# A change to a kernel

A Trainium2 kernel in raw Bass. Each change is traced through the code before it is run; then its result is given, and at the end why.

## The inputs

From the reference program:

~~~python
kernel_name = 'mk_hybrid_d1_jaxref_r8_8ed3bf'
~~~

The reference program's inputs, by name, type and shape:

~~~text
L0_attn_a_hidden_tokens: float32 [2, 2048, 128]
L0_attn_a_W_in: float32 [128, 644]
L0_attn_a_conv_w: float32 [384, 4]
L0_attn_a_conv_b: float32 [384]
L0_attn_a_dt_bias: float32 [4]
L0_attn_a_A_log: float32 [4]
L0_attn_a_D_param: float32 [4]
L0_attn_a_norm_w: float32 [256]
L0_attn_a_W_out: float32 [256, 128]
L0_attn_a_rms_w: float32 [128]
L0_attn_a_mlp_w1: float32 [128, 512]
L0_attn_a_mlp_b1: float32 [512]
L0_attn_a_mlp_w2: float32 [512, 128]
L0_attn_a_mlp_b2: float32 [128]
L0_attn_b_W1: float32 [64, 128]
L0_attn_b_b1: float32 [128]
L0_attn_b_W2: float32 [128, 128]
L0_attn_b_b2: float32 [128]
L0_ffn_weight: float32 [128, 128]
L0_ffn_bias: float32 [128]
~~~

## The kernel

This version passes the check below. Parts that the changes do not touch are left out, as marked.

~~~python
from contextlib import ExitStack
import numpy as np
import concourse.bass as bass
from concourse import mybir
F32 = mybir.dt.float32
I32 = mybir.dt.int32
ALU = mybir.AluOpType
ACT = mybir.ActivationFunctionType
AX_X = mybir.AxisListType.X
P = 128
B, T, D = 2, 2048, 128
C = T // P
S = T // P
# ... lines 14 to 26 left out
def run_steps(eng, count, body):
    body(0, 0)
    body(1, 1)
    with eng.Fori(1, count // 2 - 1) as pair:
# ... lines 31 to 38 left out
class Order:
    def __init__(self, eng, sem):
        self.eng, self.sem, self.value = eng, sem, 0
    def add(self, ins):
        ins.then_inc(self.sem, 1)
        self.value = self.value + 1
    def wait(self, but=0):
        self.eng.wait_ge(self.sem, self.value - but)
    def then(self, ins):
        self.add(ins)
        self.wait()
    def steps(self, count, body):
        start, per = self.value, [None]
        def one(i, u):
# ... lines 53 to 55 left out
            if isinstance(i, int):
                n = self.value - before
                if per[0] is None:
                    per[0] = n
                assert per[0] == n
        run_steps(self.eng, count, one)
        self.value = start + per[0] * count
def build(nc, x, w_in, conv_w, conv_b, dt_bias, a_log, d_param, norm_w, w_out, rms_w, mlp_w1, mlp_b1,
          mlp_w2, mlp_b2, f_w1, f_b1, f_w2, f_b2, q_w, q_b, masks, dft, idft, pos, out):
    ctx = ExitStack()
    with ctx:
# ... lines 67 to 97 left out
        Z = view(reg_zt, 0, "p (k r c) -> p k r c", k=S, r=2, c=B * D)
        TZ = view(reg_xt, 0, "p (k r c) -> p k r c", k=S, r=2, c=B * D)
# ... lines 100 to 122 left out
        XD4 = view(reg_xt, 4096, "p (u n) -> p u n", u=2, n=512)
        QV = view(reg_xt, 5120, "p (u n) -> p u n", u=2, n=512)
        QM = view(reg_xt, 6144, "p (u n) -> p u n", u=2, n=512)
        XQ = view(reg_xt, 7168, "p (u n) -> p u n", u=2, n=512)
# ... lines 127 to 175 left out
        flags = sb("flags", [P, 2])
        qs = sb("qs", [P, 2, 2, 16])
# ... lines 178 to 184 left out
        fs_ready, to_turn, turned = sem("fs_ready"), sem("to_turn"), sem("turned")
# ... lines 186 to 214 left out
        v_ready = [sem(f"v{n}_ready") for n in range(2)]
        q_ready = [sem(f"q{n}_ready") for n in range(2)]
        qt_psum = [sem(f"q{n}t_psum") for n in range(2)]
# ... lines 218 to 221 left out
        n3_ready, s1_psum, z_ready, fft_dve, fft_pool, s1i_psum, x3_ready = (
            sem(n) for n in ("n3_ready", "s1_psum", "z_ready", "fft_dve", "fft_pool", "s1i_psum", "x3_ready"))
# ... lines 224 to 226 left out
        def _(sp):
            def row(dst, src):
                return sp.dma_start(dst, src.rearrange("(o n) -> o n", o=1).broadcast_to((P, src.shape[0])))
            for dst, src in ((POS, pos), (FW1[:, :], f_w1), (FB1[:, :], f_b1.rearrange("(p o) -> p o", o=1)),
                             (FW2[:, :], f_w2)):
                sp.dma_start(dst, src).then_inc(ld_filter, 16)
# ... lines 233 to 241 left out
            sp.dma_start(G, dft.rearrange("p (s r k) -> p s r k", s=S, r=2)).then_inc(ld_g0, 16)
            row(ALB[:, :], a_log).then_inc(ld_params, 16)
            row(DPB[:, :], d_param).then_inc(ld_params, 16)
            sp.dma_start(NW[:, :], norm_w.rearrange("(m p) -> p m", p=P), allow_slow_non_contiguous=True).then_inc(ld_params, 16)
            sp.dma_start(WO[:, :, :], w_out.rearrange("(m p) n -> p m n", p=P)).then_inc(ld_params, 16)
            sp.dma_start(RW[:, :], rms_w.rearrange("(p o) -> p o", o=1)).then_inc(ld_params, 16)
            sp.dma_start(W1[:, :], mlp_w1).then_inc(ld_params, 16)
            sp.dma_start(B1[:, :], mlp_b1.rearrange("(m p) -> p m", p=P), allow_slow_non_contiguous=True).then_inc(ld_params, 16)
            sp.dma_start(W2[:, :, :], mlp_w2.rearrange("(m p) n -> p m n", p=P)).then_inc(ld_params, 16)
            row(B2[:, :], mlp_b2).then_inc(ld_params, 16)
            sp.dma_start(QW[:, :], q_w).then_inc(ld_params, 16)
            row(QB[:, :], q_b).then_inc(ld_params, 16)
            sp.wait_ge(ln1_ready, 1)
            for b in range(B):
                sp.dma_start(ln_dram[b].rearrange("c p n -> p c n"), LNN[:, :, b, :]).then_inc(ln_stored, 16)
            sp.wait_ge(ln_stored, 16 * B)
            for b in range(B):
                sp.dma_start(LNP[:, :, b, :],
                             ln_dram[b].rearrange("c p n -> (c p) n").rearrange("(p s) n -> p s n", s=S))\
                    .then_inc(ld_ln, 16)
            sp.wait_ge(fs_ready, 1)
            for b in range(B):
                sp.dma_start(XP[:, :, b, :], x[b].rearrange("(p s) d -> p s d", s=S)).then_inc(ld_xp, 16)
            for i in range(C):
                sp.wait_ge(mo_ready, i + 1)
                for b in range(B):
                    sp.dma_start(MP[i * (P // S):(i + 1) * (P // S), :, b, :],
                                 MO[:, i % 2, b, :]).then_inc(mo_stored[i % 2], 16)
            for b in range(B):
                sp.dma_start(X2[:, :, b, :], x[b].rearrange("(p s) d -> p s d", s=S)).then_inc(ld_x2, 16)
            for u in range(2):
                sp.wait_ge(mo_stored[u], 16 * B * C // 2)
            sp.dma_start(G, dft.rearrange("p (s r k) -> p s r k", s=S, r=2)).then_inc(ld_g, 16)
            sp.dma_start(GI, idft.rearrange("p (s r k) -> p s r k", s=S, r=2)).then_inc(ld_gi, 16)
            out_v = out.rearrange("b (p i s) d -> i b p s d", i=S // 2, s=2)
            def store_out(i, u):
                sp.wait_ge(ffn_done[1], i + 1)
                for b in range(B):
                    sp.dma_start(out_v[i, b, :, :, :],
                                 YO[:, u, :].rearrange("p (s b d) -> p s b d", s=2, b=B)[:, :, b, :])\
                        .then_inc(stored[u], 16)
# ... lines 283 to 301 stand in the diff
        TURNED = [(k, s0) for k in range(1, 4) for s0 in range(1, 4)]
# ... lines 303 to 311 stand in the diff
            else:
                for n, (k, s0) in enumerate(TURNED):
                    order.add(eng.tensor_scalar(tmp[:, n, :, c0:c1], z[:, 4 * k + s0, :, c0:c1],
                                                twiddle(k, s0, sg)[1], None, ALU.mult))
                order.wait()
                if not fused:
                    for k, s0 in TURNED:
                        a = z[:, 4 * k + s0, :, c0:c1]
                        order.add(eng.tensor_scalar(a, a, twiddle(k, s0, sg)[0], None, ALU.mult))
                    order.wait()
            for n, (k, s0) in enumerate(TURNED):
                cs = twiddle(k, s0, sg)[0]
                if helped:
                    eng.wait_ge(turned, before + n + 1)
                for r, op in ((0, ALU.add), (1, ALU.subtract)):
                    a, t = z[:, 4 * k + s0, r, c0:c1], tmp[:, n, 1 - r, c0:c1]
                    if fused:
                        order.add(eng.scalar_tensor_tensor(out=a, in0=a, scalar=cs, in1=t, op0=ALU.mult, op1=op))
                    else:
# ... lines 331 to 337 stand in the diff
            for b in range(B):
                lo, hi = max(c0, b * D), min(c1, (b + 1) * D)
                if lo < hi:
                    parts.append((slice(lo, hi), slice(lo - b * D, hi - b * D)))
            for c, f in parts:
                order.add(eng.tensor_tensor(tmp[:, :, 0, c], a[:, :, 1, c], FS[:, :, 1, f], ALU.mult))
                order.add(eng.tensor_tensor(tmp[:, :, 1, c], a[:, :, 0, c], FS[:, :, 1, f], ALU.mult))
            order.wait()
            for c, f in parts:
                for r in range(2):
                    order.add(eng.tensor_tensor(a[:, :, r, c], a[:, :, r, c], FS[:, :, 0, f], ALU.mult))
            order.wait()
            for c, f in parts:
                order.add(eng.tensor_tensor(dst[:, :, 0, c], a[:, :, 0, c], tmp[:, :, 0, c], ALU.subtract))
                order.add(eng.tensor_tensor(dst[:, :, 1, c], a[:, :, 1, c], tmp[:, :, 1, c], ALU.add))
            order.wait()
        X_SPLIT = B * D - POOL_COLS
        TILES = S // 2
        def stage_of(i, lag):
            return i - lag if 0 <= i - lag < TILES else None
        def rows4(i):
            return reg_xp[:, :].rearrange("p (i k d) -> p i k d", k=4, d=D)[:, i, :, :]
        def inverse_bank(s):
            return bank[s if s < S // 2 else 4 + s % 4]
        def blocks_of(a):
            return a.rearrange("p (n k) -> p n k", k=BLK)
        def wide_blocks(a):
            return a.unsqueeze(2).broadcast_to((P, a.shape[1], BLK))
        @block.gpsimd
        def _(pool):
            order = Order(pool, pool_order)
            def own_instruction():
                pool.wait_ge(consts_ready, 2)
            pool.memset(ONES[:, :], 1.0).then_inc(consts_ready, 1)
            pool.memset(HS[:, :, :], 0.0).then_inc(consts_ready, 1)
            pool.memset(UT[:, 0, :, 0:3], 0.0).then_inc(hist0_ready, 1)
            pool.wait_ge(zf_ready, S // 2)
            dft16(order, ZF, TF, FS, 1, (0, D), False)
            pool.memset(flags[:, 0:1], 0.0).then_inc(fs_ready, 1)
            pool.wait_ge(ld_proj, 16 * N_PROJ)
# ... lines 378 to 423 left out
                    stage(i + 2, u)
            run_steps(pool, C, scan)
            gate(C - 1, 1)
            def h_tail_step(i, u):
                own_instruction()
                pool.wait_ge(h_scaled, i + 1)
                pool.tensor_tensor(MP[:, i + S // 2, :, 0:D], MP[:, i + S // 2, :, 0:D], XP[:, i + S // 2, :, :],
                                   ALU.add).then_inc(h_tail, 1)
            run_steps(pool, S // 2, h_tail_step)
            pool.wait_ge(ld_x2, 16 * B)
            def mlp_residual(j):
                rt = RT[:, j % 2].rearrange("p (s b) d -> p s b d", b=B)
                if 2 * j < S // 2:
                    pool.wait_ge(h_rows, 2 * j + 2)
                else:
                    pool.wait_ge(h_tail, 2 * j + 2 - S // 2)
                if j >= 2:
                    pool.wait_ge(x1_ready, j - 1)
                order.then(pool.tensor_tensor(rt, X2[:, 2 * j:2 * j + 2], MP[:, 2 * j:2 * j + 2, :, 0:D], ALU.add))
                pool.tensor_tensor(RT[:, j % 2], RT[:, j % 2], B2[:, :].unsqueeze(1).broadcast_to((P, 4, D)),
                                   ALU.add).then_inc(rt_ready, 1)
            def quantised(j, n):
                u = j % 2
                pool.wait_ge(v_ready[n], j + 1)
                if j >= 2:
                    pool.wait_ge(qt_psum[n], j - 1)
                order.then(pool.tensor_tensor(QV[:, u, :], QV[:, u, :], QM[:, u, :], ALU.subtract))
                pool.tensor_tensor(blocks_of(XQ[:, u, :]), blocks_of(QV[:, u, :]), wide_blocks(qs[:, u, 0, :]),
                                   ALU.mult).then_inc(q_ready[n], 1)
            def ffn_residual(j, n):
                if j >= 2:
                    pool.wait_ge(ffn_done[n], j - 1)
                pool.tensor_tensor(RQ[:, j % 2, :].rearrange("p (k d) -> p k d", d=D), rows4(j),
                                   QB[:, :].unsqueeze(1).broadcast_to((P, 4, D)), ALU.add).then_inc(res_ready[n], 1)
            for i in range(TILES + 1):
                m, x, q = (stage_of(i, lag) for lag in (0, 1, 2))
                if m is not None:
                    mlp_residual(m)
                if q is not None:
                    quantised(q, 0)
# ... lines 464 to 479 stand in the diff
        def _(dve):
            order = Order(dve, dve_order)
            var_all, ST_all = var, ST
            def rsqrt(v, y, t=st_t[0], beside=lambda k: None):
                order.then(dve.tensor_scalar(t[:, :].bitcast(I32), v[:, :].bitcast(I32), 1, None,
                                             ALU.logical_shift_right))
                order.then(dve.tensor_scalar(y[:, :].bitcast(I32), t[:, :].bitcast(I32), -1.0,
                                             float(0x5f3759df), ALU.mult, ALU.add))
                for _ in range(3):
                    order.add(dve.tensor_tensor(t[:, :], y[:, :], y[:, :], ALU.mult))
                    beside(_)
                    order.wait()
                    order.then(dve.scalar_tensor_tensor(out=t[:, :], in0=t[:, :], scalar=-0.5, in1=v[:, :],
                                                        op0=ALU.mult, op1=ALU.mult))
                    order.then(dve.scalar_tensor_tensor(out=y[:, :], in0=t[:, :], scalar=1.5, in1=y[:, :],
                                                        op0=ALU.add, op1=ALU.mult))
            def moments(m, squares=False, cols=slice(0, 32)):
                a, b, c = (t[:, cols] for t in st_t)
                m, var, ST = m[:, cols], var_all[:, cols], ST_all[:, cols, :]
                order.add(dve.tensor_tensor(a[:, :], ST[:, :, 1], ST[:, :, 4], ALU.add))
                order.add(dve.tensor_tensor(b[:, :], ST[:, :, 1], ST[:, :, 4], ALU.subtract))
                order.then(dve.tensor_tensor(c[:, :], ST[:, :, 2], ST[:, :, 5], ALU.add))
                order.add(dve.tensor_scalar(m[:, :], a[:, :], 0.5, None, ALU.mult))
                order.add(dve.tensor_scalar(c[:, :], c[:, :], 1.0 / D, EPS, ALU.mult, ALU.add))
                order.then(dve.scalar_tensor_tensor(out=b[:, :], in0=b[:, :], scalar=0.25, in1=b[:, :],
                                                    op0=ALU.mult, op1=ALU.mult))
                order.then(dve.tensor_tensor(var[:, :], b[:, :], c[:, :], ALU.add))
                if squares:
                    order.then(dve.tensor_tensor(b[:, :], m[:, :], m[:, :], ALU.mult))
                    order.then(dve.tensor_tensor(var[:, :], var[:, :], b[:, :], ALU.add))
            def quantise(src, v, m, sc, inv, beside=lambda k: None):
                def then(k, ins):
                    order.add(ins)
                    done = order.value
                    beside(k)
                    dve.wait_ge(dve_order, done)
                then(0, dve.tensor_reduce(sc, blocks_of(src), AX_X, ALU.max, apply_absolute_value=True))
                then(1, dve.tensor_scalar(sc, sc, 1.0 / 7.5, 1e-30, ALU.mult, ALU.max))
                then(2, dve.reciprocal(inv, sc))
                then(3, dve.tensor_tensor(blocks_of(v), blocks_of(src), wide_blocks(inv), ALU.mult))
                then(4, dve.tensor_scalar(m.bitcast(I32), v.bitcast(I32), 0x7f800000, None, ALU.bitwise_and))
                then(5, dve.tensor_scalar(m, m, 1.0, 1.5 * 2.0 ** 20, ALU.max, ALU.mult))
                return dve.tensor_tensor(v, v, m, ALU.add)
# ... lines 523 to 532 left out
            order.wait()
            dve.wait_ge(ld_proj, 16 * N_PROJ)
            for k in range(TAPS):
                ins = dve.tensor_tensor(WC[:, k, :], WI[:, 2 * DIN:2 * DIN + 2 * NS], CWB[:, :, k], ALU.mult)
# ... lines 537 to 550 left out
            def conv(i, u):
# ... lines 552 to 560 left out
                for k in range(1, TAPS):
                    for m in range(2):
                        order.wait(1)
                        ins = dve.scalar_tensor_tensor(out=XC[:, u, m], in0=raw(m, k), scalar=CW[:, m, k:k + 1],
# ... lines 565 to 588 left out
            order.then(quantise(QW[:, :], SQ[:, 0, 0:P], SQ[:, 0, P:], qs[:, 0, 0, 0:NB], qs[:, 0, 1, 0:NB]))
            order.then(dve.tensor_tensor(SQ[:, 0, 0:P], SQ[:, 0, 0:P], SQ[:, 0, P:], ALU.subtract))
            dve.tensor_tensor(blocks_of(QW[:, :]), blocks_of(SQ[:, 0, 0:P]), wide_blocks(qs[:, 0, 0, 0:NB]),
                              ALU.mult).then_inc(wq_ready, 1)
            dve.wait_ge(dt_log, 1)
            order.then(dve.scalar_tensor_tensor(out=DT[:, :, :, :], in0=DTR[:, :, :, :], scalar=0.0,
# ... lines 595 to 605 left out
            def operands(i, u):
# ... lines 607 to 616 left out
                for b in range(B):
                    dve.wait_ge(exp_ready, 2 * i + b + 1)
                    ins = dve.tensor_tensor(MT[:, u, b], ES[:, u, b], GM[:, b, :].unsqueeze(1).broadcast_to((P, NH, P)),
                                            ALU.mult)
                ins.then_inc(operands_ready, 1)
            def results(i, u):
# ... lines 623 to 632 left out
                for b in range(B):
                    ins = dve.tensor_tensor(YN[:, u, b], bank[7 - 2 * b][:, 0:256].rearrange("p (h d) -> p h d", d=HD),
# ... lines 635 to 652 left out
            order.then(dve.tensor_scalar(var[:, :], MP[:, :, :, D:D + 1].rearrange("p s b o -> p (s b o)"),
                                         1.0 / DIN, EPS, ALU.mult, ALU.add))
            rsqrt(var, rgate)
            dve.memset(flags[:, 1:2], 0.0).then_inc(rgate_ready, 1)
# ... lines 657 to 661 left out
            def h_step(i, u):
                for b in range(B):
                    ins = dve.scalar_tensor_tensor(out=MP[:, i, b, 0:D], in0=MP[:, i, b, 0:D],
                                                   scalar=col(rgate, i, b), in1=XP[:, i, b, :],
                                                   op0=ALU.mult, op1=ALU.add)
                ins.then_inc(h_rows, 1)
                if reused(i, 1):
                    dve.wait_ge(h_rows, i)
                    row_stats(MP, i - 1)
            run_steps(dve, S // 2, h_step)
            dve.wait_ge(h_rows, S // 2)
            order.then(row_stats(MP, S // 2 - 1))
            moments(mean, squares=True, cols=slice(0, S))
            def tail_stats(s):
                dve.wait_ge(h_tail, s - S // 2 + 1)
                order.add(row_stats(MP, s))
            rsqrt(var[:, 0:S], rstd[:, 0:S], st_t[0][:, 0:S], lambda k: tail_stats(S // 2 + k))
            def hn(j, k):
                if k == 0 and j >= 2:
                    dve.wait_ge(hnt_psum, j - 1)
                ins = dve.tensor_scalar(HN[:, j % 2, k, :], MP[:, 2 * j + k // B, k % B, 0:D],
                                        rstd[:, 4 * j + k:4 * j + k + 1], None, ALU.mult)
                if k == 3:
                    ins.then_inc(hn_ready, 1)
            def mlp_out(j):
                dve.wait_ge(down_ready, j + 1)
                dve.wait_ge(rt_ready, j + 1)
                dve.tensor_tensor(rows4(j), bank[3][:, :].rearrange("p (k d) -> p k d", d=D), RT[:, j % 2], ALU.add)\
                    .then_inc(x1_ready, 1)
            def ffn_out(j):
                dve.wait_ge(ffn_psum[0], j + 1)
                dve.wait_ge(res_ready[0], j + 1)
                dve.tensor_tensor(rows4(j), bank[5][:, :].rearrange("p (k d) -> p k d", d=D),
                                  RQ[:, j % 2, :].rearrange("p (k d) -> p k d", d=D), ALU.add)\
                    .then_inc(ffn_done[0], 1)
            def row_moments(j, done, at, rows):
                dve.wait_ge(done, j + 1)
                for k in rows:
                    ins = dve.bn_stats(ST[:, at + k, :], rows4(j)[:, k, :])
                order.add(ins)
            def quant(j, n, beside=lambda k: None):
                u = j % 2
# ... lines 704 to 711 stand in the diff
            for s in range(S // 2 + 3, S):
                tail_stats(s)
            order.wait()
            moments(mean, squares=True, cols=slice(S, 2 * S))
            rsqrt(var[:, S:], rstd[:, S:], st_t[0][:, S:])
            for i in range(TILES + 3):
                nxt, x, q, f = (stage_of(i, lag) for lag in (-2, 1, 2, 3))
                def beside(k):
                    if x is not None:
                        if k == 0:
                            mlp_out(x)
                        if k in (1, 2):
                            row_moments(x, x1_ready, 0, (2 * k - 2, 2 * k - 1))
                    if f is not None:
                        if k == 3:
                            ffn_out(f)
                        if k in (4, 5):
                            row_moments(f, ffn_done[0], 4, (2 * k - 8, 2 * k - 7))
                if q is not None and q < TILES - 1:
                    quant(q, 0, beside)
                else:
                    for k in range(6):
                        beside(k)
                def hn_beside(k):
                    if nxt is not None:
                        hn(nxt, k)
                if x is None and f is None:
                    for k in range(4):
                        hn_beside(k)
                    continue
                order.wait()
                cols = slice(0 if x is not None else 4, 8 if f is not None else 4)
                nm, rs = rows_nmr[:, i % 2, cols], rows_rstd[:, i % 2, cols]
                moments(mean, cols=cols)
                rsqrt(var[:, cols], rs, st_t[0][:, cols], hn_beside)
                hn_beside(3)
                dve.scalar_tensor_tensor(out=nm, in0=mean[:, cols], scalar=-1.0, in1=rs, op0=ALU.mult, op1=ALU.mult)\
                    .then_inc(rows_ln, 1)
                dve.wait_ge(rows_ln, max(i, 1))
                if f is not None:
                    if f >= 2:
                        dve.wait_ge(s1_psum, 2 * f - 2)
                    for k in range(4):
# ... lines 755 to 769 stand in the diff
                                  XP[:, s, :, :], ALU.add).then_inc(x3_ready, 1)
            def x3_moments(s):
                dve.wait_ge(x3_ready, s + 1)
                for b in range(B):
                    ins = dve.bn_stats(ST[:, 2 * s + b, :], XP[:, s, b, :])
                order.add(ins)
            def factors(cols):
                order.wait()
                moments(mean, cols=cols)
                rsqrt(var[:, cols], rstd[:, cols], st_t[0][:, cols])
                dve.scalar_tensor_tensor(out=nmr[:, cols], in0=mean[:, cols], scalar=-1.0, in1=rstd[:, cols],
                                         op0=ALU.mult, op1=ALU.mult).then_inc(lnq_ready, 1)
            def finish(j):
                u = j % 2
                dve.wait_ge(ffn_psum[1], j + 1)
                dve.wait_ge(res_ready[1], j + 1)
                if j >= 2:
                    dve.wait_ge(stored[u], 8 * B * (j - u))
                dve.tensor_tensor(YO[:, u, :], bank[2 + u][:, :], RQ[:, u, :], ALU.add)\
                    .then_inc(ffn_done[1], 1)
            for s in range(S // 2):
                x3(s)
                if s >= 1:
                    x3_moments(s - 1)
            x3_moments(S // 2 - 1)
            factors(slice(0, S))
            for i in range(TILES + 2):
                q, f = stage_of(i, 0), stage_of(i, 2)
                def beside(k):
                    s = S // 2 + 4 * q + k
                    if k < 4:
                        x3(s)
                    if 1 <= k < 5:
                        x3_moments(s - 1)
                if i == 2:
                    factors(slice(S, 2 * S))
                if q is not None and q < 2:
                    quant(q, 1, beside)
                elif q is not None:
                    quant(q, 1, lambda k: finish(f) if k == 3 else None)
                else:
                    finish(f)
        @block.scalar
        def _(act):
# ... lines 814 to 944 left out
            def xhat(j, n, factors):
                if j >= 2:
                    act.wait_ge(v_ready[n], j - 1)
                for k in range(4):
                    nm, rs = factors(k)
                    ins = act.activation(XD4[:, j % 2, k * D:(k + 1) * D], rows4(j)[:, k, :], ACT.Identity,
                                         bias=nm, scale=rs)
                ins.then_inc(xhat_ready[n], 1)
            def take_q(j, n, src):
                act.wait_ge(qt_psum[n], j + 1)
                if j >= 2:
                    act.wait_ge(ffn_psum[n], j - 1)
                act.activation(XDT[:, j % 2, :], src[:, :], ACT.Copy).then_inc(qt_ready[n], 1)
            def take_z(s):
                act.wait_ge(s1_psum, s + 1)
                act.activation(Z[:, s, :, :].rearrange("p r c -> p (r c)"), bank[6 + s % 2][:, :], ACT.Copy)\
                    .then_inc(z_ready, 1)
            act.wait_ge(rgate_ready, 1)
            def h_scale(i, u):
                for b in range(B):
                    ins = act.activation(MP[:, i + S // 2, b, 0:D], MP[:, i + S // 2, b, 0:D], ACT.Copy,
                                         scale=rgate[:, :].rearrange("p (s b) -> p s b", b=B)[:, i + S // 2, b:b + 1])
                ins.then_inc(h_scaled, 1)
            run_steps(act, S // 2, h_scale)
            take_hnt(0)
            for i in range(TILES + 4):
                m, nxt, x, t, z = (stage_of(i, lag) for lag in (0, -1, 1, 2, 4))
                for f in range(FM):
                    if m is not None:
                        mlp_silu(m, f)
                    if z is not None and f < 2:
                        take_z(2 * z + f)
                if nxt is not None:
                    take_hnt(nxt)
                if x is not None:
                    act.wait_ge(rows_ln, i)
                    xhat(x, 0, lambda k: (rows_nmr[:, i % 2, k:k + 1], rows_rstd[:, i % 2, k:k + 1]))
                if t is not None and t < TILES - 1:
                    take_q(t, 0, bank[4])
                if x == TILES - 1:
                    take_q(x, 0, bank[4])
            c = slice(X_SPLIT, B * D)
            for n_turn, sg in enumerate((1, -1)):
                act.wait_ge(to_turn, n_turn + 1)
                for n, (k, s0) in enumerate(TURNED):
                    cs, sn = twiddle(k, s0, sg)
# ... lines 991 to 996 stand in the diff
                    act.wait_ge(lnq_ready, 1 if x < TILES // 2 else 2)
                    xhat(x, 1, lambda k: (nmr[:, 4 * x + k:4 * x + k + 1], rstd[:, 4 * x + k:4 * x + k + 1]))
                if t is not None:
                    take_q(t, 1, bank[t % 2])
        @block.tensor
        def _(pe):
            pe.wait_ge(ld_filter, 16 * N_FILTER)
            for q in range(4):
                pe.matmul(bank[q][:, :], FW1[:, :], POS[:, q * 512:(q + 1) * 512], start=True, stop=True)\
                    .then_inc(f1_ready, 1)
            for q in range(4):
                pe.wait_ge(gelu_ready, q + 1)
                for s in range(4 * q, 4 * q + 4):
                    mm = pe.matmul(bank[4 + q][:, (s % 4) * D:(s % 4 + 1) * D], FHT[:, s * P:(s + 1) * P],
                                   FW2[:, :], start=True, stop=True)
                mm.then_inc(f2_ready, 1)
            pe.wait_ge(ld_g0, 16)
            for q in range(S // 2):
                pe.wait_ge(filt_ready, q // 2 + 1)
                if q >= 4:
                    pe.wait_ge(zf_ready, q - 3)
                for s in (2 * q, 2 * q + 1):
                    for r in range(2):
                        o = (s % 2) * 256 + r * P
                        mm = pe.matmul(bank[q % 4][:, o:o + P], G[:, s, r, :], FILT[:, s, :], start=True, stop=True)
                mm.then_inc(f3_ready, 1)
            pe.wait_ge(ld_proj, 16 * N_PROJ)
            pe.wait_ge(weights_ready, 1)
            pe.wait_ge(zf_ready, S // 2)
            def turn(i, u):
                pe.wait_ge(un_ready, i + 1)
                if reused(i, 1):
                    pe.wait_ge(ut_ready, i)
                for b in range(B):
                    mm = pe.transpose(bank[7][:, b * P:(b + 1) * P], UN[:, u, b, :], IDENT)
                mm.then_inc(unt_ready, 1)
            def project(i, u):
                pe.wait_ge(ut_ready, i + 1)
                if reused(i, 1):
                    pe.wait_ge(z_silu, i)
# ... lines 1037 to 1156 left out
            pe.wait_ge(intra_read, C)
            pe.transpose(bank[7][:, 256:384], QW[:, :], IDENT).then_inc(wqt_ready, 1)
            pe.wait_ge(wdt_ready, 1)
            def hn_turn(j):
                pe.wait_ge(hn_ready, j + 1)
                if j >= 1:
                    pe.wait_ge(hnt_ready, j)
                for k in range(4):
                    mm = pe.transpose(bank[0][:, k * P:(k + 1) * P], HN[:, j % 2, k, :], IDENT)
                mm.then_inc(hnt_psum, 1)
            def up(j):
                pe.wait_ge(hnt_ready, j + 1)
                for f in range(FM):
                    if FM * j + f >= 2:
                        pe.wait_ge(h1_ready, FM * j + f - 1)
                    pe.matmul(bank[1 + f % 2][:, :], W1[:, f * P:(f + 1) * P],
                              HNT[:, :, :].rearrange("p k n -> p (k n)"), start=True, stop=True)\
                        .then_inc(up_ready, 1)
            def down(j):
                pe.wait_ge(h1_ready, FM * (j + 1))
                if j >= 1:
                    pe.wait_ge(x1_ready, j)
                for k in range(4):
                    for f in range(FM):
                        mm = pe.matmul(bank[3][:, k * D:(k + 1) * D], H1T[:, f, k * P:(k + 1) * P], W2[:, f, :],
                                       start=(f == 0), stop=(f == FM - 1))
                mm.then_inc(down_ready, 1)
            def q_turn(j, n, dst, before):
                pe.wait_ge(q_ready[n], j + 1)
                if before > 0:
                    pe.wait_ge(qt_ready[n], before)
                for k in range(4):
                    mm = pe.transpose(dst[:, k * P:(k + 1) * P], XQ[:, j % 2, k * D:(k + 1) * D], IDENT)
                mm.then_inc(qt_psum[n], 1)
            def product(j, n, dst, before):
                pe.wait_ge(qt_ready[n], j + 1)
                if before > 0:
                    pe.wait_ge(ffn_done[n], before)
                for k in range(4):
                    mm = pe.matmul(dst[:, k * D:(k + 1) * D], XDT[:, j % 2, k * P:(k + 1) * P], WDT[:, :],
# ... lines 1197 to 1203 stand in the diff
                    mm = pe.matmul(bank[6 + s % 2][:, r * 256:(r + 1) * 256], G[:, s, r, :], N3[:, s // 2 % 2, s % 2, :],
                                   start=True, stop=True)
                mm.then_inc(s1_psum, 1)
            hn_turn(0)
            pe.wait_ge(ld_g, 16)
            for i in range(TILES + 3):
                m, nxt, q, z = (stage_of(i, lag) for lag in (0, -1, 2, 3))
                if m is not None:
                    up(m)
                if nxt is not None:
                    hn_turn(nxt)
                if m is not None:
                    down(m)
                if q is not None and q < TILES - 1:
                    q_turn(q, 0, bank[4], q)
                if z is not None:
                    first_stage(2 * z)
                    first_stage(2 * z + 1)
                if q is not None and q < TILES - 1:
                    product(q, 0, bank[5], q)
                if i == TILES:
# ... lines 1225 to 1233 stand in the diff
                    mm = pe.matmul(inverse_bank(s)[:, 0:256], GI[:, s, r, :], Z[:, s, r, :], start=(r == 0), stop=(r == 1))
                mm.then_inc(s1i_psum, 1)
            for s in range(S):
                last_stage(s)
            for j in range(TILES):
                q_turn(j, 1, bank[j % 2], j - 1)
                product(j, 1, bank[2 + j % 2], j - 1)
def constants():
    i = np.arange(P)
    masks = np.concatenate([np.eye(P), i[:, None] <= i[None, :], i[:, None] > i[None, :]], axis=1)
    k = i + 0.25
    s = np.arange(S)
    ang = 2 * np.pi * (k[None, None, :] * i[:, None, None] / P + k[None, None, :] * s[None, :, None] / T)
    fwd = np.stack([np.cos(ang), -np.sin(ang)], axis=2)
    inv = np.stack([np.cos(ang), -np.sin(ang)], axis=2).transpose(3, 1, 2, 0) / T
    t = np.arange(T, dtype=np.float32)[:, None]
    div = np.exp(np.arange(0, FQ, 2, dtype=np.float32) * np.float32(-np.log(np.float32(10000.0)) / FQ))
    a = (t * div.astype(np.float32)).astype(np.float32)
    pe = np.zeros((T, FQ))
    pe[:, 0::2], pe[:, 1::2] = np.sin(a.astype(np.float64)), np.cos(a.astype(np.float64))
    pos = pe.reshape(P, S, FQ).transpose(2, 1, 0).reshape(FQ, T)
    f = lambda z: np.ascontiguousarray(z, dtype=np.float32)
    return {"masks": f(masks), "dft": f(fwd.reshape(P, -1)), "idft": f(inv.reshape(P, -1)), "pos": f(pos)}
_INS = ['L0_attn_a_hidden_tokens', 'L0_attn_a_W_in', 'L0_attn_a_conv_w', 'L0_attn_a_conv_b', 'L0_attn_a_dt_bias',
        'L0_attn_a_A_log', 'L0_attn_a_D_param', 'L0_attn_a_norm_w', 'L0_attn_a_W_out', 'L0_attn_a_rms_w',
        'L0_attn_a_mlp_w1', 'L0_attn_a_mlp_b1', 'L0_attn_a_mlp_w2', 'L0_attn_a_mlp_b2', 'L0_attn_b_W1',
        'L0_attn_b_b1', 'L0_attn_b_W2', 'L0_attn_b_b2', 'L0_ffn_weight', 'L0_ffn_bias']
def kernel(**inputs):
    import numpy as _np
    import concourse.bacc as _bacc
    from concourse import mybir as _mybir
    from concourse.bass_utils import run_bass_kernel_spmd as _run
    nc = _bacc.Bacc("TRN2", target_bir_lowering=False, num_devices=1)
    arrays, args = {}, []
    named = [(n, _np.ascontiguousarray(inputs[n])) for n in _INS] + list(constants().items())
    for name, a in named:
        arrays[f"in_{name}_dram"] = a
        args.append(nc.dram_tensor(f"in_{name}_dram", a.shape, _mybir.dt.from_np(a.dtype), kind="ExternalInput").ap())
    args.append(nc.dram_tensor("out_0_dram", (B, T, D), F32, kind="ExternalOutput").ap())
    build(nc, *args)
    r = _run(nc, [arrays], core_ids=[0])
    return r.results[0]["out_0_dram"]
~~~

## The check

Each version is built for the chip and then run in the instruction-level simulator with its race detector on. The run must end, and the outputs must be finite and agree with the reference within bounds. A version can fail by a data race, a semaphore race, a deadlock, NaN or inf, wrong values, a read of memory that it has not written, or a refusal by the build. The simulator fills memory that was never written with NaN and refuses most reads of bytes that still belong to an earlier tile. The race detector takes semaphore waits and drains, with what follows from them, as order. Queue order serves between TensorE's matmuls and transposes, except in the row-tile case below; on another engine it does not order a compute instruction's write after an earlier compute instruction's read, whatever the distance. It also counts as data races, when nothing orders them, two engines on one PSUM bank and 32-partition quadrant, reads included; two matmuls from different row tiles of one tiling mode into one bank and quadrant; and two Pool instructions in which different Q7 cores both read or both write the same 16 partitions, the cores being counted from each operand's start partition. A wait on an engine's compute instruction covers its earlier compute instructions. Most reads of SBUF or PSUM bytes last written under another tensor's name are refused, padding included.

## Change 1, to the kernel above

~~~diff
--- before.py
+++ after.py
@@ -283,19 +283,28 @@
             run_steps(sp, S // 2, store_out)
             for u in range(2):
                 sp.wait_ge(stored[u], 16 * B * S // 4)
-        def butterflies(order, ins4, tmp, dst, sg, cols):
+        def butterflies(order, ins4, tmp, dst, sg, cols, arrived=None, block_done=None):
             eng, (c0, c1) = order.eng, cols
             t = [tmp[:, 4 * j:4 * j + 4, :, c0:c1] for j in range(4)]
             d = [dst[:, 4 * j:4 * j + 4, :, c0:c1] for j in range(4)]
-            for j in range(2):
-                order.add(eng.tensor_tensor(t[j], ins4[j], ins4[j + 2], ALU.add))
-                order.add(eng.tensor_tensor(t[2 + j], ins4[j], ins4[j + 2], ALU.subtract))
+            for j, part in ((0, slice(0, 4)), (1, slice(0, 4))) if arrived is None else (
+                    (0, slice(0, 4)), (1, slice(0, 2)), (1, slice(2, 4))):
+                if arrived is not None:
+                    arrived(S // 2 + 4 * j + part.stop)
+                order.add(eng.tensor_tensor(t[j][:, part], ins4[j][:, part], ins4[j + 2][:, part], ALU.add))
+                order.add(eng.tensor_tensor(t[2 + j][:, part], ins4[j][:, part], ins4[j + 2][:, part], ALU.subtract))
             order.wait()
+            up, down = (ALU.add, ALU.subtract) if sg > 0 else (ALU.subtract, ALU.add)
             order.add(eng.tensor_tensor(d[0], t[0], t[1], ALU.add))
+            order.add(eng.tensor_tensor(d[1][:, :, 0], t[2][:, :, 0], t[3][:, :, 1], up))
+            if block_done is not None:
+                order.wait(1)
+                block_done()
+            order.add(eng.tensor_tensor(d[1][:, :, 1], t[2][:, :, 1], t[3][:, :, 0], down))
             order.add(eng.tensor_tensor(d[2], t[0], t[1], ALU.subtract))
-            up, down = (ALU.add, ALU.subtract) if sg > 0 else (ALU.subtract, ALU.add)
-            order.add(eng.tensor_tensor(d[1][:, :, 0], t[2][:, :, 0], t[3][:, :, 1], up))
-            order.add(eng.tensor_tensor(d[1][:, :, 1], t[2][:, :, 1], t[3][:, :, 0], down))
+            if block_done is not None:
+                order.wait(1)
+                block_done()
             order.add(eng.tensor_tensor(d[3][:, :, 0], t[2][:, :, 0], t[3][:, :, 1], down))
             order.add(eng.tensor_tensor(d[3][:, :, 1], t[2][:, :, 1], t[3][:, :, 0], up))
             order.wait()
@@ -303,9 +312,9 @@
         def twiddle(k, s0, sg):
             ang = 2 * np.pi * k * s0 / 16
             return float(np.cos(ang)), sg * float(np.sin(ang))
-        def dft16(order, z, tmp, dst, sg, cols, fused, helped=None):
+        def dft16(order, z, tmp, dst, sg, cols, fused, helped=None, arrived=None, block_done=None):
             eng, (c0, c1) = order.eng, cols
-            butterflies(order, [z[:, 4 * j:4 * j + 4, :, c0:c1] for j in range(4)], tmp, z, sg, cols)
+            butterflies(order, [z[:, 4 * j:4 * j + 4, :, c0:c1] for j in range(4)], tmp, z, sg, cols, arrived)
             if helped:
                 to_turn, turned, before = helped
                 eng.memset(flags[:, 0:1], 0.0).then_inc(to_turn, 1)
@@ -331,7 +340,8 @@
                         order.add(eng.tensor_tensor(a, a, t, op))
             order.wait()
             z4 = z.rearrange("p (k s) r c -> p k s r c", s=4)
-            butterflies(order, [z4[:, :, j, :, c0:c1] for j in range(4)], tmp, dst, sg, cols)
+            butterflies(order, [z4[:, :, j, :, c0:c1] for j in range(4)], tmp, dst, sg, cols,
+                        block_done=block_done)
         def multiply(order, a, tmp, dst, cols):
             eng, (c0, c1) = order.eng, cols
             parts = []
@@ -464,16 +474,17 @@
                 if x is not None:
                     pool.wait_ge(x1_ready, x + 1)
                     ffn_residual(x, 0)
-                if x == TILES - 1:
-                    quantised(x, 0)
-            pool.wait_ge(z_ready, S)
+            pool.wait_ge(qt_psum[0], TILES)
             cols = (X_SPLIT, B * D)
-            dft16(order, Z, TZ, Z, 1, cols, False, (to_turn, turned, 0))
+            dft16(order, Z, TZ, Z, 1, cols, False, (to_turn, turned, 0), lambda n: pool.wait_ge(z_ready, n))
             multiply(order, Z, TZ, Z, cols)
-            dft16(order, Z, TZ, Z, -1, cols, False, (to_turn, turned, len(TURNED)))
-            pool.memset(flags[:, 0:1], 0.0).then_inc(fft_pool, 1)
+            def block_done():
+                pool.memset(flags[:, 0:1], 0.0).then_inc(fft_pool, 1)
+            dft16(order, Z, TZ, Z, -1, cols, False, (to_turn, turned, len(TURNED)), block_done=block_done)
+            block_done()
             for j in range(TILES):
-                quantised(j, 1)
+                if j < TILES - 1:
+                    quantised(j, 1)
                 pool.wait_ge(x3_ready, 2 * j + 2)
                 ffn_residual(j, 1)
         @block.vector
@@ -704,8 +715,15 @@
                 dve.wait_ge(xhat_ready[n], j + 1)
                 if j >= 2:
                     dve.wait_ge(q_ready[n], j - 1)
-                quantise(XD4[:, u, :], QV[:, u, :], QM[:, u, :], qs[:, u, 0, :], qs[:, u, 1, :], beside)\
-                    .then_inc(v_ready[n], 1)
+                v = quantise(XD4[:, u, :], QV[:, u, :], QM[:, u, :], qs[:, u, 0, :], qs[:, u, 1, :], beside)
+                if j < TILES - 1:
+                    v.then_inc(v_ready[n], 1)
+                    return
+                order.then(v)
+                dve.wait_ge(qt_psum[n], j)
+                order.then(dve.tensor_tensor(QV[:, u, :], QV[:, u, :], QM[:, u, :], ALU.subtract))
+                dve.tensor_tensor(blocks_of(XQ[:, u, :]), blocks_of(QV[:, u, :]), wide_blocks(qs[:, u, 0, :]),
+                                  ALU.mult).then_inc(q_ready[n], 1)
             for j in range(2):
                 for k in range(4):
                     hn(j, k)
@@ -755,15 +773,17 @@
                         ins = dve.tensor_scalar(N3[:, f % 2].rearrange("p s (b d) -> p (s b) d", b=B)[:, k, :],
                                                 rows4(f)[:, k, :], rows_rstd[:, i % 2, 4 + k:5 + k],
                                                 rows_nmr[:, i % 2, 4 + k:5 + k], ALU.mult, ALU.add)
-                    ins.then_inc(n3_ready, 1)
+                        if k % B == B - 1:
+                            ins.then_inc(n3_ready, 1)
                 if x == TILES - 1:
                     quant(x, 0)
-            dve.wait_ge(z_ready, S)
             cols = (0, X_SPLIT)
-            dft16(order, Z, TZ, Z, 1, cols, True)
+            dft16(order, Z, TZ, Z, 1, cols, True, arrived=lambda n: dve.wait_ge(z_ready, n))
             multiply(order, Z, TZ, Z, cols)
-            dft16(order, Z, TZ, Z, -1, cols, True)
-            dve.memset(flags[:, 1:2], 0.0).then_inc(fft_dve, 1)
+            def block_done():
+                dve.memset(flags[:, 1:2], 0.0).then_inc(fft_dve, 1)
+            dft16(order, Z, TZ, Z, -1, cols, True, block_done=block_done)
+            block_done()
             def x3(s):
                 dve.wait_ge(s1i_psum, s + 1)
                 dve.tensor_tensor(XP[:, s, :, :], inverse_bank(s)[:, 0:256].rearrange("p (b d) -> p b d", b=B),
@@ -991,6 +1011,7 @@
                     a = Z[:, 4 * k + s0, :, c]
                     act.activation(TZ[:, n, :, c], a, ACT.Copy, scale=sn)
                     act.activation(a, a, ACT.Copy, scale=cs).then_inc(turned, 1)
+            act.wait_ge(fft_pool, 3)
             for i in range(TILES + 2):
                 x, t = stage_of(i, 0), stage_of(i, 2)
                 if x is not None:
@@ -1197,7 +1218,7 @@
                                    start=True, stop=True)
                 mm.then_inc(ffn_psum[n], 1)
             def first_stage(s):
-                pe.wait_ge(n3_ready, s // 2 + 1)
+                pe.wait_ge(n3_ready, s + 1)
                 if s >= 2:
                     pe.wait_ge(z_ready, s - 1)
                 for r in range(2):
@@ -1225,9 +1246,10 @@
                     q_turn(i - 1, 0, bank[4], i - 1)
                     product(i - 1, 0, bank[5], i - 1)
             pe.wait_ge(ld_gi, 16)
-            pe.wait_ge(fft_dve, 1)
-            pe.wait_ge(fft_pool, 1)
             def last_stage(s):
+                if s in (0, S // 4, S // 2):
+                    pe.wait_ge(fft_dve, min(4 * s // S, 2) + 1)
+                    pe.wait_ge(fft_pool, min(4 * s // S, 2) + 1)
                 if s >= S // 2:
                     pe.wait_ge(x3_ready, s - 3)
                 for r in range(2):
~~~

### Trace

**Step 1. The hunks.**
1. `butterflies` gains `arrived` and `block_done`; the second input pair can be split into parts 0:2 and 2:4; the order of outputs becomes d[0], d[1], d[2], d[3], with `order.wait(1)` and `block_done()` after the second and the fourth output instruction.
2. `dft16` passes `arrived` to its first `butterflies` and `block_done` to its second.
3. Pool: `quantised(7, 0)` and the wait `z_ready >= 16` go; `qt_psum[0] >= 8` comes; `fft_pool` is raised three times; `quantised(7, 1)` goes.
4. DVE `quant`: for j = 7 it does the subtraction into QV and the product into XQ, and raises `q_ready[n]`.
5. DVE: `n3_ready` is raised twice per tile; the z wait is split; `fft_dve` is raised three times.
6. Act waits for `fft_pool >= 3` before the second FFN.
7. PE: `first_stage` waits for `n3_ready >= s + 1`; `last_stage` waits for the fft semaphores at s = 0, 4, 8.

**Step 2. Input pieces.** With `arrived`, the call values are 8+4 = 12, 8+4+2 = 14 and 8+4+4 = 16. Piece (0, 0:4) reads Z rows 0..3 and 8..11, and needs `take_z(11)`, count 12. Piece (1, 0:2) reads rows 4, 5, 12, 13: count 14. Piece (1, 2:4) reads 6, 7, 14, 15: count 16. Writes go only to TZ. With `arrived` None the ZF call runs the same two whole pieces as before. Values are covered.

**Step 3. TZ aliases on `reg_xt`.** A TZ row is 2*256 = 512 floats. Rows 8, 9 are XD4 (4096), 10, 11 QV (5120), 12, 13 QM (6144), 14, 15 XQ (7168). Can DVE write rows 8..11 after `z_ready >= 12` while something still reads them? PE issues `first_stage(11)` at i = 8, before `q_turn(7)`. DVE's own `quant(7, 0)` runs at its i = 8, however, and i = 9 and i = 10 follow with `moments` and its `order.then` waits. Those cover the earlier XQ product reading QV[:, 1]. XD4 is read only by DVE here, and Act's write was awaited through `xhat_ready`.

Rows 14, 15 are XQ, read by PE in `q_turn(7)`. DVE writes them after count 16. `first_stage(12)` is issued after `q_turn(7)`, and its `s1_psum` leads to z_ready 13; TensorE matmuls complete in program order (the Trainium skill, "TensorE: Matmul & The Clock Gate"). That read is finished.

**Step 4. The same for Pool.** `pool.wait_ge(qt_psum[0], TILES)` follows PE's `q_ready[0] >= 8`, raised by DVE's last XQ product. So XD4, QV, QM and XQ are all free before Pool's first TZ write.

**Step 5. TZ rows 0..7, floats 0..4095.** The views on that range are in left-out lines. X2 holds 16*2*128 = 4096 floats, which would fit it, and its last reader is `mlp_residual(7)`, ahead of Pool's dft; DVE got `rt_ready >= 8` after its X2 read. A view such as XDT or N3 placed there would be exposed by the weaker wait. No printed line puts one there.

**Step 6. Two engines on `q_ready`.** Pool raises it seven times, DVE the eighth. Could DVE's increment meet PE's wait for 7? DVE first passes `dve.wait_ge(qt_psum[n], j)` = 7, which needs `q_turn(6)`, which itself waited for `q_ready >= 7`. The order is fixed. DVE's own wait is for 6, earlier in program order. `v_ready` ends at 7; the largest remaining wait is Pool's j+1 = 7 for j = 6, and Act's is 6.

XQ[:, 1] was last read for j = 5, count 6, covered by 7. Pool's writes to QV[:, 1] for j = 5 are covered by `q_ready >= 6`. The two new operands are SBUF tensors of the forms Pool used, legal on VectorE. The v result is awaited by `order.then(v)`, as is the subtraction.

**Step 7. Does the wait for 7 close a cycle?** n = 0: `q_turn(6)` at PE i = 8 needs Pool's `quantised(6)` at Pool i = 8, which needs v 7 from DVE `quant(6)`, issued earlier at DVE i = 8. It needs `qt_ready >= 6` from Act i = 7. No instruction behind DVE's wait is involved.
n = 1: `q_turn(6)` follows `product(5)`, which needs `ffn_done[1] >= 4`, `finish(3)` at DVE i = 5, and `qt_ready >= 6`, Act i = 7. That in turn follows `xhat(7)` with v 6. Pool's `ffn_residual(5)` needs ffn_done 4. `finish(5)` at k = 3 of DVE i = 7 needs `product(5)` and residual 5, both reachable. It closes free.

**Step 8. Output blocks.** After d[0] and d[1] real, `order.wait(1)` proves d[0] complete; the memset raises 1. After d[1] imaginary and d[2], `wait(1)` proves all of d[1]; raise to 2. The final `order.wait()` and `block_done()` give 3. PE: s = 0 waits for 1 (rows 0..3), s = 4 for min(1, 2)+1 = 2 (rows 4..7), s = 8 for 3. Rows match on both column ranges. The repeated memsets of one flag column have order waits between them which cover the earlier memset, so no write pair is loose.

**Step 9. PSUM for `last_stage`.** s = 0..7 use banks 0..7 while DVE and Pool still work on SBUF. fft counts of 1 follow z_ready 16, so Act's `take_z` on banks 6, 7 and `take_q(7)` on bank 4 are finished, and DVE's `ffn_out(7)` on bank 5 is behind it by program order plus order waits. s = 8 on bank 4 needs `x3_ready >= 5`, the read of s = 4.

**Step 10. What the earlier inverse loses.** `lnq_ready` 1 now needs only s1i 8, so only fft_pool 2. Act's `xhat(0, 1)` writes XD4, TZ rows 8, 9, which Pool reads for d[3]. `act.wait_ge(fft_pool, 3)` closes that. DVE's QV and QM writes follow `xhat_ready[1]`, hence the same wait. DVE's `x3` for s < 8 writes XP only, and Pool's `ffn_residual(7, 0)` read precedes fft_pool 1.

**Step 11. `n3_ready`.** k = 1 and k = 3 raise it: 2f+1 when N3[f%2, 0] is ready, 2f+2 for the second half. `first_stage(s)` with s = 2f waits for 2f+1; s = 15 waits for 16 of 16. DVE's reuse wait `s1_psum >= 2f-2` covers tile f-2.

**Step 12. Weighing.** No fault was found in the printed lines. The riskiest new access is Act's XD4 write against Pool's last TZ reads, closed by `act.wait_ge(fft_pool, 3)`; the residual doubt is the unprinted layout of floats 0..4095. The forecast is that the version passes.

Verdict before the run: it passes the check (chance of passing: 86 in 100).

### Result

The version passed the check.

## Why change 1 passed

A near version failed with a semaphore race:

~~~text
SemaphoreRace: DVE (I-2223) increments semaphore 196:q0_ready from 7 to 8 and is not ordered after PE (I-4665)'s wait for it >= 7, which can be met by Pool (I-568) (incremented it to 7) and also by this update: on hardware the wait may pass after either.
~~~

From that version to this one:

~~~diff
--- before.py
+++ after.py
@@ -721,5 +721,5 @@
                     return
                 order.then(v)
-                dve.wait_ge(qt_psum[n], j - 1)
+                dve.wait_ge(qt_psum[n], j)
                 order.then(dve.tensor_tensor(QV[:, u, :], QV[:, u, :], QM[:, u, :], ALU.subtract))
                 dve.tensor_tensor(blocks_of(XQ[:, u, :]), blocks_of(QV[:, u, :]), wide_blocks(qs[:, u, 0, :]),
@@ -1012,4 +1012,5 @@
                     act.activation(TZ[:, n, :, c], a, ACT.Copy, scale=sn)
                     act.activation(a, a, ACT.Copy, scale=cs).then_inc(turned, 1)
+            act.wait_ge(fft_pool, 3)
             for i in range(TILES + 2):
                 x, t = stage_of(i, 0), stage_of(i, 2)
~~~

The easiest place to break is `q_ready[0]`. Pool raises it for tiles 0 to 6 and DVE for tile 7, while PE's `q_turn(6)` waits for `j + 1` = 7. DVE's increment must be ordered after that wait, or after Pool's seven increments that the wait counts.

`dve.wait_ge(qt_psum[n], j)` ensures this. With j = 7 it needs `qt_psum` = 7, which is raised by the last transpose of `q_turn(6)`, issued after PE's own wait for 7. The seventh increment is therefore Pool's and the eighth DVE's.

The near version had `j - 1` = 6, which proves only `q_turn(5)`. That was enough for the reuse of `XQ[:, 1]`, last read for tile 5, but not for the count. The message says exactly this: DVE raises `q0_ready` from 7 to 8, "not ordered after" PE's wait for >= 7, which Pool's update also meets.

On a chip, DVE's increment arriving before Pool's seventh could let PE transpose `XQ[:, 0]` before tile 6 is written (not run). The deciding rule comes from the message: a wait must not be open to being met by either of two engines' increments when nothing orders them. The new wait closes no cycle, since `q_turn(6)` needs Pool's `quantised(6)` and DVE's `quant(6)`, both ahead of DVE's wait.

The trace in hindsight. The forecast was right. Step 6 decided it: two engines on `q_ready`, and the wait for 7 that fixes the order of their increments. The near version's message confirms that point. Step 7 rightly tested the same wait for a cycle, on both values of n. Step 5 rested on left-out views of `reg_xt` floats 0 to 4095; the pass settles that doubt for the checker, without showing the layout.

To carry over. When the last increment of a semaphore moves to another engine, check that this engine first waits on something issued after the consumer's previous wait, or that its increment is ordered after the increments which that wait counts. A wait that only frees the reused buffer may be one count too low.
